# A change to a kernel

A Trainium2 kernel in Tile. Each change is traced through the code before it is run; then its result is given, and at the end why.

## The inputs

From the reference program:

~~~python
kernel_name = 'mk_adj_preln_d2_adj_512_5e125e'
~~~

The reference program's inputs, by name, type and shape:

~~~text
x: float32 [128, 128, 512]
adj: float32 [128, 128, 128]
L0_gnn_W1: float32 [1024, 512]
L0_gnn_b1: float32 [1024]
L0_gnn_gamma: float32 [1024]
L0_gnn_beta: float32 [1024]
L0_gnn_W2: float32 [512, 1024]
L0_gnn_b2: float32 [512]
L1_gnn_W: float32 [512, 1024]
~~~

## The kernel

This version passes the check below.

~~~python
from contextlib import ExitStack
import concourse.bass as bass
import concourse.tile as tile
from concourse import mybir
from concourse._compat import with_exitstack
FP = mybir.dt.float32
AF = mybir.ActivationFunctionType
ALU = mybir.AluOpType
AX = mybir.AxisListType
PSUM = bass.MemoryType.PSUM
DRAM = bass.MemoryType.DRAM
EPS_LN = 1e-5
EPS_DEG = 1e-6
TINY = 1.1754943508222875e-38
@with_exitstack
def gnn_kernel(
    ctx: ExitStack,
    tc: tile.TileContext,
    x: bass.AP,
    adj: bass.AP,
    w1t: bass.AP,
    b1: bass.AP,
    gamma: bass.AP,
    beta: bass.AP,
    w2t: bass.AP,
    b2: bass.AP,
    wt: bass.AP,
    out: bass.AP,
):
    nc = tc.nc
    N, C, D = x.shape
    DH = w1t.shape[1]
    P = 128
    KD, KH = D // P, DH // P
    assert C == P and D == 512 and DH == 2 * D
    const = ctx.enter_context(tc.tile_pool(name="const", bufs=1))
    pool = ctx.enter_context(tc.tile_pool(name="pool", bufs=2))
    dram = ctx.enter_context(tc.tile_pool(name="dram", bufs=3, space=DRAM))
    psum = ctx.enter_context(tc.tile_pool(name="psum", bufs=7, space=PSUM))
    psmall = ctx.enter_context(tc.tile_pool(name="psmall", bufs=1, space=PSUM))
    def bank(name):
        return psum.tile([P, 512], FP, tag="ps", name=name)
    X, ADJ, ADJB = {}, {}, {}
    B = 32
    Q = P // B
    def load_blocks(dst, src):
        for j in range(Q):
            nc.sync.dma_start(
                out=dst[B * j : B * (j + 1), :].rearrange("b (i a) -> b i a", a=B),
                in_=src.rearrange("(i b) (j a) -> j b i a", b=B, a=B)[j],
            )
    def spread_blocks(dst, src, width, tag):
        K = width // P
        t = pool.tile([P, width], FP, tag=tag + "bt", name="bt")
        nc.vector.transpose(t, src)
        d = dram.tile([P, width], FP, tag=tag + "d", name="scratch")
        nc.sync.dma_start(out=d, in_=t)
        for jj in range(Q):
            for i in range(Q):
                nc.sync.dma_start(
                    out=dst[B * jj : B * (jj + 1), :, B * i : B * (i + 1)],
                    in_=d[B * i : B * (i + 1)].rearrange("a (j k b) -> j a k b", j=Q, k=K)[jj],
                )
    def load(b):
        X[b] = pool.tile([P, D], FP, tag="x", name="x_t", bufs=5)
        ADJ[b] = pool.tile([P, P], FP, tag="adj", name="adj_t", bufs=4)
        ADJB[b] = pool.tile([P, P], FP, tag="adjb", name="adjb", bufs=4)
        nc.sync.dma_start(out=ADJ[b], in_=adj[b])
        load_blocks(ADJB[b], adj[b])
        nc.sync.dma_start(out=X[b], in_=x[b])
    w1 = const.tile([P, KD, DH], FP, name="w1")
    w2 = const.tile([P, KH, D], FP, name="w2")
    w3 = const.tile([P, 2 * KD, D], FP, name="w3")
    b1_bc = const.tile([P, DH], FP, name="b1_bc")
    b2_bc = const.tile([P, D], FP, name="b2_bc")
    gb = const.tile([P, 2, KH], FP, name="gb")
    nc.scalar.dma_start(out=w1, in_=w1t.rearrange("(k p) h -> p k h", p=P))
    nc.scalar.dma_start(out=b1_bc, in_=b1.partition_broadcast(P))
    for jj in range(Q):
        part = slice(B * jj, B * (jj + 1))
        for i, v in enumerate((gamma, beta)):
            src = v.rearrange("(l a) (j h) -> j a h l", a=B, j=Q)[jj]
            for h in range(2):
                nc.gpsimd.dma_start(out=gb[part, i, 4 * h : 4 * h + 4], in_=src[:, h, :])
        nc.gpsimd.dma_start(out=w2[part], in_=w2t.rearrange("(j k a) o -> j a k o", j=Q, a=B)[jj])
    nc.gpsimd.dma_start(out=b2_bc, in_=b2.partition_broadcast(P))
    for jj in range(Q):
        nc.gpsimd.dma_start(out=w3[B * jj : B * (jj + 1), :KD, :],
                            in_=wt[:D].rearrange("(j k a) o -> j a k o", j=Q, a=B)[jj])
    nc.gpsimd.dma_start(out=w3[:, KD:, :], in_=wt[D:].rearrange("(k p) o -> p k o", p=P))
    eps = const.tile([P, 1], FP, name="eps")
    nc.vector.memset(eps, EPS_LN)
    betas = const.tile([P, KH, P], FP, name="betas")
    c0 = const.tile([P, D], FP, name="c0")
    def prepare_w2():
        nc.vector.tensor_copy(betas, gb[:, 1, :].unsqueeze(2).to_broadcast([P, KH, P]))
        pc = bank("pc")
        for k in range(KH):
            nc.tensor.matmul(pc, betas[:, k, :], w2[:, k, :], start=(k == 0), stop=(k == KH - 1))
        nc.vector.tensor_copy(c0, pc)
        for k in range(KH):
            nc.vector.tensor_scalar(w2[:, k, :], w2[:, k, :], gb[:, 0, k : k + 1], None, ALU.mult)
    def ln_stats(src, width, tag):
        st = pool.tile([P, width // 512, 6], FP, tag=tag + "st", name="st")
        for i in range(width // 512):
            nc.vector.bn_stats(st[:, i, :], src[:, i * 512 : (i + 1) * 512])
        mv = pool.tile([P, 2], FP, tag=tag + "mv", name="mv", bufs=3)
        nc.vector.bn_aggr(mv, st.rearrange("p i s -> p (i s)"))
        sd = pool.tile([P, 1], FP, tag=tag + "sd", name="sd", bufs=3)
        nc.scalar.activation(sd, mv[:, 1:2], AF.Sqrt, bias=eps)
        return mv, sd
    def ln_scale(mv, sd, tag):
        rs = pool.tile([P, 2], FP, tag=tag + "rs", name="rs", bufs=3)
        nc.vector.reciprocal(rs[:, 0:1], sd)
        nc.vector.scalar_tensor_tensor(rs[:, 1:2], mv[:, 0:1], -1.0, rs[:, 0:1], ALU.mult, ALU.mult)
        return rs
    def ln_relu(dst, src, mv, sd, tag):
        rs = ln_scale(mv, sd, tag)
        nc.scalar.activation(dst, src, AF.Relu, bias=rs[:, 1:2], scale=rs[:, 0:1])
    ST1, ST2, ST3 = {}, {}, {}
    HT, ANB, ANT, SB, S, DN = ({} for _ in range(6))
    H0, XB, Z1, R, NT, G, X1, H3, H3T, AGT = ({} for _ in range(10))
    def stats_and_incidence(b):
        ST1[b] = ln_stats(X[b], D, "l1")
        a = ADJ.pop(b)
        deg = pool.tile([P, 1], FP, tag="deg", name="deg")
        nc.vector.tensor_reduce(deg, a, AX.X, ALU.add)
        rdeg = pool.tile([P, 1], FP, tag="rdeg", name="rdeg")
        nc.vector.tensor_scalar(rdeg, deg, EPS_DEG, None, ALU.max)
        nc.vector.reciprocal(rdeg, rdeg)
        an = pool.tile([P, P], FP, tag="an", name="an")
        nc.vector.tensor_scalar(an, a, rdeg, None, ALU.mult)
        d = dram.tile([P, P], FP, tag="and", name="an_scratch")
        nc.sync.dma_start(out=d, in_=an)
        ANB[b] = pool.tile([P, P], FP, tag="anb", name="anb")
        load_blocks(ANB[b], d)
        at = pool.tile([P, P], FP, tag="adjt", name="adjt")
        nc.vector.transpose(at, ADJB.pop(b))
        HT[b] = pool.tile([P, P], FP, tag="ht", name="ht", bufs=3)
        cnt = pool.tile([P, 1], FP, tag="cnt", name="cnt")
        nc.vector.tensor_scalar(HT[b], at, 0.0, None, ALU.not_equal, ALU.add, accum_out=cnt)
        be = pool.tile([P, 1], FP, tag="be", name="be")
        nc.vector.tensor_scalar(be, cnt, 1.0, None, ALU.max)
        nc.vector.reciprocal(be, be)
        SB[b] = pool.tile([P, P + 1], FP, tag="sb", name="sb", bufs=3)
        nc.vector.tensor_scalar(SB[b][:, :P], HT[b], be, None, ALU.mult)
        nc.vector.tensor_copy(SB[b][:, P : P + 1], at[:, 0:1])
    def norm_and_transposes(b):
        H0[b] = pool.tile([P, D], FP, tag="h0", name="h0", bufs=4)
        ln_relu(H0[b], X[b], *ST1.pop(b), "l1")
        ANT[b] = pool.tile([P, P], FP, tag="ant", name="ant", bufs=13)
        nc.vector.transpose(ANT[b], ANB.pop(b))
        XB[b] = pool.tile([P, D], FP, tag="xb", name="xb", bufs=11)
        nc.gpsimd.tensor_tensor(XB[b], X.pop(b), H0[b], ALU.add)
    def node_matrix(b):
        ps = psmall.tile([P, P + 1], FP, tag="ps_s", name="ps_s")
        nc.tensor.matmul(ps, HT.pop(b), SB.pop(b), start=True, stop=True)
        S[b] = pool.tile([P, P], FP, tag="s", name="s", bufs=11)
        nc.scalar.activation(S[b], ps[:, :P], AF.Copy)
        dn = pool.tile([P, 1], FP, tag="dn", name="dn")
        nc.vector.tensor_copy(dn, ps[:, P : P + 1])
        inv = pool.tile([P, 1], FP, tag="inv", name="inv")
        nc.vector.tensor_scalar(inv, dn, TINY, None, ALU.max)
        nc.vector.reciprocal(inv, inv)
        DN[b] = pool.tile([P, 1], FP, tag="dinv", name="dinv", bufs=11)
        nc.vector.scalar_tensor_tensor(DN[b], dn, 0.0, inv, ALU.is_gt, ALU.mult)
    def conv1_nodes(b):
        pz = bank("pz1")
        h = H0.pop(b)
        for k in range(KD):
            nc.tensor.matmul(pz[:, k * P : (k + 1) * P], h[:, k * P : (k + 1) * P], S[b],
                             start=True, stop=True)
        Z1[b] = pool.tile([P, KD, P], FP, tag="z1", name="z1")
        nc.scalar.activation(Z1[b].rearrange("p k c -> p (k c)"), pz, AF.Copy)
    def conv1_weights(b):
        z = Z1.pop(b)
        R[b] = pool.tile([P, DH], FP, tag="r", name="r", bufs=4)
        for j in range(DH // 512):
            cols = slice(j * 512, (j + 1) * 512)
            po = bank("po1")
            for k in range(KD):
                nc.tensor.matmul(po, z[:, k, :], w1[:, k, cols], start=(k == 0), stop=(k == KD - 1))
            nc.vector.scalar_tensor_tensor(R[b][:, cols], po, DN[b], b1_bc[:, cols], ALU.mult, ALU.add)
        nc.scalar.activation(R[b], R[b], AF.Relu)
    def inner_stats(b):
        ST2[b] = ln_stats(R[b], DH, "l2")
    def inner_norm(b):
        mv, sd = ST2.pop(b)
        rs = pool.tile([P, 1], FP, tag="l2rs", name="l2rs")
        nc.vector.reciprocal(rs, sd)
        nc.vector.tensor_scalar(R[b], R[b], mv[:, 0:1], rs, ALU.subtract, ALU.mult)
    def inner_transposes(b):
        NT[b] = pool.tile([P, KH, P], FP, tag="nt", name="nt", bufs=3)
        spread_blocks(NT[b], R.pop(b), DH, "n")
    def conv2_weights(b):
        n = NT.pop(b)
        pg = bank("pg")
        for k in range(KH):
            nc.tensor.matmul(pg, n[:, k, :], w2[:, k, :], start=(k == 0), stop=(k == KH - 1))
        G[b] = pool.tile([P, D], FP, tag="g", name="g")
        nc.vector.tensor_tensor(G[b], pg, c0, ALU.add)
        nc.gpsimd.tensor_tensor(XB[b], XB[b], b2_bc, ALU.add)
    def conv2_nodes(b):
        py = bank("py")
        nc.tensor.matmul(py, S.pop(b), G.pop(b), start=True, stop=True)
        X1[b] = pool.tile([P, D], FP, tag="x1", name="x1", bufs=5)
        nc.vector.scalar_tensor_tensor(X1[b], py, DN.pop(b), XB.pop(b), ALU.mult, ALU.add)
        ST3[b] = ln_stats(X1[b], D, "l3")
    def norm_layer1(b):
        H3[b] = pool.tile([P, D], FP, tag="h3", name="h3", bufs=3)
        ln_relu(H3[b], X1[b], *ST3.pop(b), "l3")
        H3T[b] = pool.tile([P, KD, P], FP, tag="h3t", name="h3t", bufs=4)
        spread_blocks(H3T[b], H3[b], D, "h")
    def aggregate(b):
        h, an = H3.pop(b), ANT.pop(b)
        pa = bank("pag")
        for k in range(KD):
            nc.tensor.matmul(pa[:, k * P : (k + 1) * P], h[:, k * P : (k + 1) * P], an,
                             start=True, stop=True)
        AGT[b] = pool.tile([P, KD, P], FP, tag="agt", name="agt")
        nc.scalar.activation(AGT[b].rearrange("p k c -> p (k c)"), pa, AF.Copy)
    def finish(b):
        h, g = H3T.pop(b), AGT.pop(b)
        po = bank("po2")
        for k in range(2 * KD):
            lhs = h[:, k, :] if k < KD else g[:, k - KD, :]
            nc.tensor.matmul(po, lhs, w3[:, k, :], start=(k == 0), stop=(k == 2 * KD - 1))
        o = pool.tile([P, D], FP, tag="o", name="o", bufs=3)
        nc.vector.scalar_tensor_tensor(o, po, 0.0, X1.pop(b), ALU.max, ALU.add)
        nc.sync.dma_start(out=out[b], in_=o)
    ahead = 2
    stages = [
        (0, load),
        (ahead, stats_and_incidence),
        (ahead + 1, norm_and_transposes),
        (ahead + 2, node_matrix),
        (ahead + 3, conv1_nodes),
        (ahead + 4, conv1_weights),
        (ahead + 5, inner_stats),
        (ahead + 6, inner_norm),
        (ahead + 7, inner_transposes),
        (ahead + 9, conv2_weights),
        (ahead + 10, conv2_nodes),
        (ahead + 11, norm_layer1),
        (ahead + 12, aggregate),
        (ahead + 13, finish),
    ]
    for t in range(N + stages[-1][0]):
        if t == ahead + 5:
            prepare_w2()
        if t < N:
            load(t)
        for lag, stage in reversed(stages[1:]):
            if 0 <= t - lag < N:
                stage(t - lag)
_OUT = ((128, 128, 512), "float32")
def kernel(x, adj, L0_gnn_W1, L0_gnn_b1, L0_gnn_gamma, L0_gnn_beta, L0_gnn_W2, L0_gnn_b2, L1_gnn_W):
    import numpy as np
    import concourse.bacc as bacc
    from concourse.bass_utils import run_bass_kernel_spmd
    given = {
        "x": np.asarray(x),
        "adj": np.asarray(adj),
        "w1t": np.asarray(L0_gnn_W1).T,
        "b1": np.asarray(L0_gnn_b1),
        "gamma": np.asarray(L0_gnn_gamma).reshape(-1, 128).T,
        "beta": np.asarray(L0_gnn_beta).reshape(-1, 128).T,
        "w2t": np.asarray(L0_gnn_W2).T,
        "b2": np.asarray(L0_gnn_b2),
        "wt": np.asarray(L1_gnn_W).T,
    }
    nc = bacc.Bacc("TRN2", target_bir_lowering=False, num_devices=1)
    arrays, args = {}, []
    for name, a in given.items():
        a = np.ascontiguousarray(a)
        arrays[f"in_{name}_dram"] = a
        args.append(nc.dram_tensor(f"in_{name}_dram", a.shape, mybir.dt.from_np(a.dtype), kind="ExternalInput").ap())
    shape, dtype = _OUT
    args.append(nc.dram_tensor("out_dram", shape, mybir.dt.from_np(np.dtype(dtype)), kind="ExternalOutput").ap())
    with tile.TileContext(nc) as tc:
        gnn_kernel(tc, *args)
    r = run_bass_kernel_spmd(nc, [arrays], core_ids=[0])
    return r.results[0]["out_dram"]
~~~

## The check

Each version is built for the chip and then run in the instruction-level simulator with its race detector on. The run must end, and the outputs must be finite and agree with the reference within bounds. A version can fail by a data race, a semaphore race, a deadlock, NaN or inf, wrong values, a read of memory that it has not written, or a refusal by the build. The simulator fills memory that was never written with NaN and refuses most reads of bytes that still belong to an earlier tile. Tile gives a tile its slot at its first write; tiles of one tag take their slots in the order in which the code first writes them, while other ready work may be reordered; a deadlock over slots is found when the kernel is built.

## Change 1, to the kernel above

~~~diff
--- before.py
+++ after.py
@@ -31,228 +31,452 @@
     N, C, D = x.shape
     DH = w1t.shape[1]
     P = 128
+    B = 32
+    Q = P // B
     KD, KH = D // P, DH // P
-    assert C == P and D == 512 and DH == 2 * D
+    NP = N // 2
+    assert C == P and D == 512 and DH == 2 * D and N % 2 == 0
+    ADD, SUB, MUL, MAX = ALU.add, ALU.subtract, ALU.mult, ALU.max
     const = ctx.enter_context(tc.tile_pool(name="const", bufs=1))
     pool = ctx.enter_context(tc.tile_pool(name="pool", bufs=2))
     dram = ctx.enter_context(tc.tile_pool(name="dram", bufs=3, space=DRAM))
-    psum = ctx.enter_context(tc.tile_pool(name="psum", bufs=7, space=PSUM))
-    psmall = ctx.enter_context(tc.tile_pool(name="psmall", bufs=1, space=PSUM))
+    psum = ctx.enter_context(tc.tile_pool(name="psum", bufs=6, space=PSUM))
     def bank(name):
-        return psum.tile([P, 512], FP, tag="ps", name=name)
+        return psum.tile([P, 512], FP, tag="w", name=name)
+    def small_bank(name):
+        return psum.tile([P, 512], FP, tag="n", name=name, bufs=2)
     X, ADJ, ADJB = {}, {}, {}
-    B = 32
-    Q = P // B
     def load_blocks(dst, src):
         for j in range(Q):
             nc.sync.dma_start(
-                out=dst[B * j : B * (j + 1), :].rearrange("b (i a) -> b i a", a=B),
-                in_=src.rearrange("(i b) (j a) -> j b i a", b=B, a=B)[j],
+                out=dst[B * j : B * (j + 1)].rearrange("b g (i a) -> b g i a", a=B),
+                in_=src.rearrange("g (i b) (j a) -> j b g i a", b=B, a=B)[j],
             )
-    def spread_blocks(dst, src, width, tag):
-        K = width // P
-        t = pool.tile([P, width], FP, tag=tag + "bt", name="bt")
-        nc.vector.transpose(t, src)
-        d = dram.tile([P, width], FP, tag=tag + "d", name="scratch")
-        nc.sync.dma_start(out=d, in_=t)
-        for jj in range(Q):
-            for i in range(Q):
-                nc.sync.dma_start(
-                    out=dst[B * jj : B * (jj + 1), :, B * i : B * (i + 1)],
-                    in_=d[B * i : B * (i + 1)].rearrange("a (j k b) -> j a k b", j=Q, k=K)[jj],
-                )
-    def load(b):
-        X[b] = pool.tile([P, D], FP, tag="x", name="x_t", bufs=5)
-        ADJ[b] = pool.tile([P, P], FP, tag="adj", name="adj_t", bufs=4)
-        ADJB[b] = pool.tile([P, P], FP, tag="adjb", name="adjb", bufs=4)
-        nc.sync.dma_start(out=ADJ[b], in_=adj[b])
-        load_blocks(ADJB[b], adj[b])
-        nc.sync.dma_start(out=X[b], in_=x[b])
-    w1 = const.tile([P, KD, DH], FP, name="w1")
-    w2 = const.tile([P, KH, D], FP, name="w2")
-    w3 = const.tile([P, 2 * KD, D], FP, name="w3")
+    def load(p):
+        pair = slice(2 * p, 2 * p + 2)
+        ADJ[p] = pool.tile([P, 2, P], FP, tag="adj", name="adj_t", bufs=1)
+        ADJB[p] = pool.tile([P, 2, P], FP, tag="adjb", name="adjb", bufs=1)
+        X[p] = pool.tile([P, 2, D], FP, tag="x", name="x_t", bufs=4)
+        nc.sync.dma_start(out=ADJ[p], in_=adj[pair].rearrange("g c e -> c g e"))
+        load_blocks(ADJB[p], adj[pair])
+        nc.sync.dma_start(out=X[p], in_=x[pair].rearrange("g c d -> c g d"))
     b1_bc = const.tile([P, DH], FP, name="b1_bc")
     b2_bc = const.tile([P, D], FP, name="b2_bc")
     gb = const.tile([P, 2, KH], FP, name="gb")
-    nc.scalar.dma_start(out=w1, in_=w1t.rearrange("(k p) h -> p k h", p=P))
-    nc.scalar.dma_start(out=b1_bc, in_=b1.partition_broadcast(P))
-    for jj in range(Q):
-        part = slice(B * jj, B * (jj + 1))
-        for i, v in enumerate((gamma, beta)):
-            src = v.rearrange("(l a) (j h) -> j a h l", a=B, j=Q)[jj]
-            for h in range(2):
-                nc.gpsimd.dma_start(out=gb[part, i, 4 * h : 4 * h + 4], in_=src[:, h, :])
-        nc.gpsimd.dma_start(out=w2[part], in_=w2t.rearrange("(j k a) o -> j a k o", j=Q, a=B)[jj])
-    nc.gpsimd.dma_start(out=b2_bc, in_=b2.partition_broadcast(P))
-    for jj in range(Q):
-        nc.gpsimd.dma_start(out=w3[B * jj : B * (jj + 1), :KD, :],
-                            in_=wt[:D].rearrange("(j k a) o -> j a k o", j=Q, a=B)[jj])
-    nc.gpsimd.dma_start(out=w3[:, KD:, :], in_=wt[D:].rearrange("(k p) o -> p k o", p=P))
     eps = const.tile([P, 1], FP, name="eps")
     nc.vector.memset(eps, EPS_LN)
-    betas = const.tile([P, KH, P], FP, name="betas")
+    def operands(tag, k, n):
+        return {m: const.tile([P, k, n], FP, name=tag + m)
+                for m in ("b11", "b21", "b22", "t1", "t2", "t3", "t4")}
+    w1, w2, w3 = operands("w1", 2, 512), operands("w2", 4, 256), operands("w3", 2, 512)
+    BLOCKS = (("b11", 0, 0), ("t3", 0, 1), ("b22", 1, 1), ("b21", 1, 0))
+    def load_w1():
+        for m, rows, cols in BLOCKS:
+            nc.scalar.dma_start(
+                out=w1[m],
+                in_=w1t[256 * rows : 256 * rows + 256, 512 * cols : 512 * cols + 512]
+                .rearrange("(k p) h -> p k h", p=P))
+    def load_small():
+        nc.sync.dma_start(out=b1_bc, in_=b1.partition_broadcast(P))
+        for jj in range(Q):
+            for i, v in enumerate((gamma, beta)):
+                src = v.rearrange("(l a) (j h) -> j a h l", a=B, j=Q)[jj]
+                for h in range(2):
+                    nc.sync.dma_start(out=gb[B * jj : B * (jj + 1), i, 4 * h : 4 * h + 4],
+                                      in_=src[:, h, :])
+        nc.sync.dma_start(out=b2_bc, in_=b2.partition_broadcast(P))
+    def load_w2():
+        for jj in range(Q):
+            src = w2t.rearrange("(j k a) o -> j a k o", j=Q, a=B)[jj]
+            for m, rows, cols in BLOCKS:
+                nc.gpsimd.dma_start(
+                    out=w2[m][B * jj : B * (jj + 1)],
+                    in_=src[:, 4 * rows : 4 * rows + 4, 256 * cols : 256 * cols + 256])
+    def load_w3():
+        for jj in range(Q):
+            src = wt.rearrange("(n j k a) o -> j a n k o", n=2, j=Q, a=B)[jj]
+            for m, rows, cols in BLOCKS:
+                nc.gpsimd.dma_start(out=w3[m][B * jj : B * (jj + 1)],
+                                    in_=src[:, cols, 2 * rows : 2 * rows + 2, :])
+    def weight_sums(w, eng):
+        eng.tensor_tensor(w["t1"], w["t3"], w["b11"], SUB)
+        nc.gpsimd.tensor_tensor(w["t3"], w["b22"], w["t3"], SUB)
+        eng.tensor_tensor(w["t2"], w["b22"], w["t1"], SUB)
+        eng.tensor_tensor(w["t4"], w["b21"], w["t2"], SUB)
     c0 = const.tile([P, D], FP, name="c0")
     def prepare_w2():
-        nc.vector.tensor_copy(betas, gb[:, 1, :].unsqueeze(2).to_broadcast([P, KH, P]))
-        pc = bank("pc")
+        pc = small_bank("pc")
         for k in range(KH):
-            nc.tensor.matmul(pc, betas[:, k, :], w2[:, k, :], start=(k == 0), stop=(k == KH - 1))
+            betas = pool.tile([P, P], FP, tag="betas", name="betas")
+            nc.vector.tensor_copy(betas, gb[:, 1, k : k + 1].to_broadcast([P, P]))
+            for cols, ms in enumerate((("b11", "b21"), ("t3", "b22"))):
+                nc.tensor.matmul(pc[:, 256 * cols : 256 * cols + 256], betas,
+                                 w2[ms[k // 4]][:, k % 4, :], start=(k == 0 and cols == 0),
+                                 stop=(k == KH - 1), skip_group_check=True)
         nc.vector.tensor_copy(c0, pc)
-        for k in range(KH):
-            nc.vector.tensor_scalar(w2[:, k, :], w2[:, k, :], gb[:, 0, k : k + 1], None, ALU.mult)
-    def ln_stats(src, width, tag):
+        for m, rows in (("t3", 0), ("b11", 0), ("b22", 1), ("b21", 1)):
+            for k in range(4):
+                nc.scalar.activation(w2[m][:, k, :], w2[m][:, k, :], AF.Copy,
+                                     scale=gb[:, 0, 4 * rows + k : 4 * rows + k + 1])
+        weight_sums(w2, nc.vector)
+    def ln_stats(src, mv, tag):
+        width = src.shape[-1]
         st = pool.tile([P, width // 512, 6], FP, tag=tag + "st", name="st")
         for i in range(width // 512):
             nc.vector.bn_stats(st[:, i, :], src[:, i * 512 : (i + 1) * 512])
-        mv = pool.tile([P, 2], FP, tag=tag + "mv", name="mv", bufs=3)
         nc.vector.bn_aggr(mv, st.rearrange("p i s -> p (i s)"))
-        sd = pool.tile([P, 1], FP, tag=tag + "sd", name="sd", bufs=3)
-        nc.scalar.activation(sd, mv[:, 1:2], AF.Sqrt, bias=eps)
-        return mv, sd
-    def ln_scale(mv, sd, tag):
-        rs = pool.tile([P, 2], FP, tag=tag + "rs", name="rs", bufs=3)
-        nc.vector.reciprocal(rs[:, 0:1], sd)
-        nc.vector.scalar_tensor_tensor(rs[:, 1:2], mv[:, 0:1], -1.0, rs[:, 0:1], ALU.mult, ALU.mult)
+    def ln_scale(mv, tag):
+        sd = pool.tile([P, 2], FP, tag=tag + "sd", name="sd")
+        nc.scalar.activation(sd, mv[:, :, 1], AF.Sqrt, bias=eps)
+        rs = pool.tile([P, 2, 2], FP, tag=tag + "rs", name="rs")
+        nc.vector.reciprocal(rs[:, 0, :], sd)
+        nc.vector.scalar_tensor_tensor(rs[:, 1, :], mv[:, :, 0], -1.0, rs[:, 0, :], MUL, MUL)
         return rs
-    def ln_relu(dst, src, mv, sd, tag):
-        rs = ln_scale(mv, sd, tag)
-        nc.scalar.activation(dst, src, AF.Relu, bias=rs[:, 1:2], scale=rs[:, 0:1])
-    ST1, ST2, ST3 = {}, {}, {}
-    HT, ANB, ANT, SB, S, DN = ({} for _ in range(6))
-    H0, XB, Z1, R, NT, G, X1, H3, H3T, AGT = ({} for _ in range(10))
-    def stats_and_incidence(b):
-        ST1[b] = ln_stats(X[b], D, "l1")
-        a = ADJ.pop(b)
-        deg = pool.tile([P, 1], FP, tag="deg", name="deg")
-        nc.vector.tensor_reduce(deg, a, AX.X, ALU.add)
-        rdeg = pool.tile([P, 1], FP, tag="rdeg", name="rdeg")
-        nc.vector.tensor_scalar(rdeg, deg, EPS_DEG, None, ALU.max)
-        nc.vector.reciprocal(rdeg, rdeg)
-        an = pool.tile([P, P], FP, tag="an", name="an")
-        nc.vector.tensor_scalar(an, a, rdeg, None, ALU.mult)
-        d = dram.tile([P, P], FP, tag="and", name="an_scratch")
-        nc.sync.dma_start(out=d, in_=an)
-        ANB[b] = pool.tile([P, P], FP, tag="anb", name="anb")
-        load_blocks(ANB[b], d)
-        at = pool.tile([P, P], FP, tag="adjt", name="adjt")
-        nc.vector.transpose(at, ADJB.pop(b))
-        HT[b] = pool.tile([P, P], FP, tag="ht", name="ht", bufs=3)
-        cnt = pool.tile([P, 1], FP, tag="cnt", name="cnt")
-        nc.vector.tensor_scalar(HT[b], at, 0.0, None, ALU.not_equal, ALU.add, accum_out=cnt)
-        be = pool.tile([P, 1], FP, tag="be", name="be")
-        nc.vector.tensor_scalar(be, cnt, 1.0, None, ALU.max)
-        nc.vector.reciprocal(be, be)
-        SB[b] = pool.tile([P, P + 1], FP, tag="sb", name="sb", bufs=3)
-        nc.vector.tensor_scalar(SB[b][:, :P], HT[b], be, None, ALU.mult)
-        nc.vector.tensor_copy(SB[b][:, P : P + 1], at[:, 0:1])
-    def norm_and_transposes(b):
-        H0[b] = pool.tile([P, D], FP, tag="h0", name="h0", bufs=4)
-        ln_relu(H0[b], X[b], *ST1.pop(b), "l1")
-        ANT[b] = pool.tile([P, P], FP, tag="ant", name="ant", bufs=13)
-        nc.vector.transpose(ANT[b], ANB.pop(b))
-        XB[b] = pool.tile([P, D], FP, tag="xb", name="xb", bufs=11)
-        nc.gpsimd.tensor_tensor(XB[b], X.pop(b), H0[b], ALU.add)
-    def node_matrix(b):
-        ps = psmall.tile([P, P + 1], FP, tag="ps_s", name="ps_s")
-        nc.tensor.matmul(ps, HT.pop(b), SB.pop(b), start=True, stop=True)
-        S[b] = pool.tile([P, P], FP, tag="s", name="s", bufs=11)
-        nc.scalar.activation(S[b], ps[:, :P], AF.Copy)
-        dn = pool.tile([P, 1], FP, tag="dn", name="dn")
-        nc.vector.tensor_copy(dn, ps[:, P : P + 1])
-        inv = pool.tile([P, 1], FP, tag="inv", name="inv")
-        nc.vector.tensor_scalar(inv, dn, TINY, None, ALU.max)
+    def seven(w, left, kk, n, hooks, fill):
+        A, Bb, Cc = bank("pA"), bank("pB"), bank("pC")
+        A, Bb, Cc = A[:, :n], Bb[:, :n], Cc[:, :n]
+        def product(dst, lhs, rhs, first):
+            for k in range(kk):
+                nc.tensor.matmul(dst, left[lhs](k), w[rhs][:, k, :], start=(first and k == 0),
+                                 stop=(k == kk - 1), skip_group_check=True)
+        for name, dst, lhs, rhs, first in (
+            ("p1", A, "a11", "b11", True),
+            ("p2", Bb, "a12", "b21", True),
+            ("p6", A, "s2", "t2", False),
+            ("p5", Cc, "s1", "t1", True),
+            ("p7", A, "s3", "t3", False),
+            ("fill", None, None, None, None),
+            ("p4", A, "a22", "t4", False),
+            ("p3", Cc, "s4", "b22", False),
+        ):
+            if dst is None:
+                for f in fill:
+                    f()
+            else:
+                product(dst, lhs, rhs, first)
+            if hooks["bg"]:
+                for f in hooks["bg"].pop(0):
+                    f()
+            if name in hooks:
+                hooks[name](A, Bb, Cc)
+    MV, RS = {}, {}
+    HT, ANT, SB, S, DN = ({} for _ in range(5))
+    H0, L1, R, NT, L2, G, X1, H3, H3T, L3, GB, OP, PZ, PS = ({} for _ in range(14))
+    def stats(p, kind, g):
+        if (kind, p) not in MV:
+            MV[kind, p] = pool.tile([P, 2, 2], FP, tag=f"mv{kind}", name="mv")
+        src = R[p][g] if kind == 2 else (X if kind == 1 else X1)[p][:, g, :]
+        ln_stats(src, MV[kind, p][:, g, :], f"l{kind}")
+    def scales(p, kind):
+        RS[kind, p] = ln_scale(MV.pop((kind, p)), f"l{kind}")
+    def prep_adj(p):
+        a = ADJ.pop(p)
+        deg = pool.tile([P, 2], FP, tag="deg", name="deg")
+        nc.vector.tensor_reduce(deg, a, AX.X, ADD)
+        nc.vector.tensor_scalar(deg, deg, EPS_DEG, None, MAX)
+        nc.vector.reciprocal(deg, deg)
+        nc.vector.tensor_tensor(a, a, deg.unsqueeze(2).to_broadcast([P, 2, P]), MUL)
+        d = dram.tile([2, P, P], FP, tag="and", name="an_scratch")
+        nc.sync.dma_start(out=d.rearrange("g c e -> c g e"), in_=a)
+        anb = pool.tile([P, 2, P], FP, tag="anb", name="anb", bufs=1)
+        load_blocks(anb, d)
+        ANT[p] = anb
+    def prep_incidence(p, part):
+        if part == 0:
+            at = pool.tile([P, 2, P], FP, tag="ht", name="adjt", bufs=1)
+            nc.vector.transpose(at.rearrange("p g c -> p (g c)"),
+                                ADJB.pop(p).rearrange("p g c -> p (g c)"))
+            SB[p] = pool.tile([P, 2, P + 1], FP, tag="sb", name="sb", bufs=1)
+            nc.vector.tensor_copy(SB[p][:, :, P : P + 1], at[:, :, 0:1])
+            nc.vector.tensor_scalar(at, at, 0.0, None, ALU.not_equal)
+            HT[p] = at
+            return
+        cnt = pool.tile([P, 2], FP, tag="cnt", name="cnt")
+        nc.vector.tensor_reduce(cnt, HT[p], AX.X, ADD)
+        nc.vector.tensor_scalar(cnt, cnt, 1.0, None, MAX)
+        nc.vector.reciprocal(cnt, cnt)
+        nc.vector.tensor_tensor(SB[p][:, :, :P], HT[p], cnt.unsqueeze(2).to_broadcast([P, 2, P]), MUL)
+    def prep_norm(p, g):
+        rs = RS[1, p]
+        if g == 0:
+            H0[p] = pool.tile([P, 2, D], FP, tag="h0", name="h0", bufs=1)
+        nc.scalar.activation(H0[p][:, g, :], X[p][:, g, :], AF.Relu,
+                             bias=rs[:, 1, g : g + 1], scale=rs[:, 0, g : g + 1])
+    def residual(p, g):
+        nc.gpsimd.tensor_tensor(X[p][:, g, :], X[p][:, g, :], H0[p][:, g, :], ADD)
+        nc.gpsimd.tensor_tensor(X[p][:, g, :], X[p][:, g, :], b2_bc, ADD)
+    def prep_ant(p):
+        anb = ANT[p]
+        ANT[p] = pool.tile([P, 2, P], FP, tag="ant", name="ant", bufs=5)
+        nc.vector.transpose(ANT[p].rearrange("p g c -> p (g c)"), anb.rearrange("p g c -> p (g c)"))
+    def node_matrix(p):
+        ps = small_bank("ps_s")
+        sb, ht = SB.pop(p), HT.pop(p)
+        for g in range(2):
+            nc.tensor.matmul(ps[:, g * 256 : g * 256 + P + 1], ht[:, g, :], sb[:, g, :],
+                             start=True, stop=True)
+        v = ps.rearrange("p (g c) -> p g c", g=2)
+        S[p] = pool.tile([P, 2, P], FP, tag="s", name="s", bufs=3)
+        nc.scalar.activation(S[p], v[:, :, :P], AF.Copy)
+        inv = pool.tile([P, 2], FP, tag="inv", name="inv")
+        nc.vector.tensor_scalar(inv, v[:, :, P], TINY, None, MAX)
         nc.vector.reciprocal(inv, inv)
-        DN[b] = pool.tile([P, 1], FP, tag="dinv", name="dinv", bufs=11)
-        nc.vector.scalar_tensor_tensor(DN[b], dn, 0.0, inv, ALU.is_gt, ALU.mult)
-    def conv1_nodes(b):
-        pz = bank("pz1")
-        h = H0.pop(b)
-        for k in range(KD):
-            nc.tensor.matmul(pz[:, k * P : (k + 1) * P], h[:, k * P : (k + 1) * P], S[b],
-                             start=True, stop=True)
-        Z1[b] = pool.tile([P, KD, P], FP, tag="z1", name="z1")
-        nc.scalar.activation(Z1[b].rearrange("p k c -> p (k c)"), pz, AF.Copy)
-    def conv1_weights(b):
-        z = Z1.pop(b)
-        R[b] = pool.tile([P, DH], FP, tag="r", name="r", bufs=4)
-        for j in range(DH // 512):
-            cols = slice(j * 512, (j + 1) * 512)
-            po = bank("po1")
+        DN[p] = pool.tile([P, 2], FP, tag="dinv", name="dinv", bufs=4)
+        nc.vector.scalar_tensor_tensor(DN[p], v[:, :, P], 0.0, inv, ALU.is_gt, MUL)
+    def left_tiles(tag, names, k):
+        return {m: pool.tile([P, k, P], FP, tag=tag + m, name=tag + m, bufs=1) for m in names}
+    def chunked(tiles):
+        return {m: (lambda k, t=t: t[:, k, :]) for m, t in tiles.items()}
+    def conv1_nodes(p):
+        h = H0[p]
+        pz = []
+        for g in range(2):
+            z = small_bank("pz")
             for k in range(KD):
-                nc.tensor.matmul(po, z[:, k, :], w1[:, k, cols], start=(k == 0), stop=(k == KD - 1))
-            nc.vector.scalar_tensor_tensor(R[b][:, cols], po, DN[b], b1_bc[:, cols], ALU.mult, ALU.add)
-        nc.scalar.activation(R[b], R[b], AF.Relu)
-    def inner_stats(b):
-        ST2[b] = ln_stats(R[b], DH, "l2")
-    def inner_norm(b):
-        mv, sd = ST2.pop(b)
-        rs = pool.tile([P, 1], FP, tag="l2rs", name="l2rs")
-        nc.vector.reciprocal(rs, sd)
-        nc.vector.tensor_scalar(R[b], R[b], mv[:, 0:1], rs, ALU.subtract, ALU.mult)
-    def inner_transposes(b):
-        NT[b] = pool.tile([P, KH, P], FP, tag="nt", name="nt", bufs=3)
-        spread_blocks(NT[b], R.pop(b), DH, "n")
-    def conv2_weights(b):
-        n = NT.pop(b)
-        pg = bank("pg")
-        for k in range(KH):
-            nc.tensor.matmul(pg, n[:, k, :], w2[:, k, :], start=(k == 0), stop=(k == KH - 1))
-        G[b] = pool.tile([P, D], FP, tag="g", name="g")
-        nc.vector.tensor_tensor(G[b], pg, c0, ALU.add)
-        nc.gpsimd.tensor_tensor(XB[b], XB[b], b2_bc, ALU.add)
-    def conv2_nodes(b):
-        py = bank("py")
-        nc.tensor.matmul(py, S.pop(b), G.pop(b), start=True, stop=True)
-        X1[b] = pool.tile([P, D], FP, tag="x1", name="x1", bufs=5)
-        nc.vector.scalar_tensor_tensor(X1[b], py, DN.pop(b), XB.pop(b), ALU.mult, ALU.add)
-        ST3[b] = ln_stats(X1[b], D, "l3")
-    def norm_layer1(b):
-        H3[b] = pool.tile([P, D], FP, tag="h3", name="h3", bufs=3)
-        ln_relu(H3[b], X1[b], *ST3.pop(b), "l3")
-        H3T[b] = pool.tile([P, KD, P], FP, tag="h3t", name="h3t", bufs=4)
-        spread_blocks(H3T[b], H3[b], D, "h")
-    def aggregate(b):
-        h, an = H3.pop(b), ANT.pop(b)
-        pa = bank("pag")
-        for k in range(KD):
-            nc.tensor.matmul(pa[:, k * P : (k + 1) * P], h[:, k * P : (k + 1) * P], an,
-                             start=True, stop=True)
-        AGT[b] = pool.tile([P, KD, P], FP, tag="agt", name="agt")
-        nc.scalar.activation(AGT[b].rearrange("p k c -> p (k c)"), pa, AF.Copy)
-    def finish(b):
-        h, g = H3T.pop(b), AGT.pop(b)
-        po = bank("po2")
-        for k in range(2 * KD):
-            lhs = h[:, k, :] if k < KD else g[:, k - KD, :]
-            nc.tensor.matmul(po, lhs, w3[:, k, :], start=(k == 0), stop=(k == 2 * KD - 1))
-        o = pool.tile([P, D], FP, tag="o", name="o", bufs=3)
-        nc.vector.scalar_tensor_tensor(o, po, 0.0, X1.pop(b), ALU.max, ALU.add)
-        nc.sync.dma_start(out=out[b], in_=o)
-    ahead = 2
-    stages = [
-        (0, load),
-        (ahead, stats_and_incidence),
-        (ahead + 1, norm_and_transposes),
-        (ahead + 2, node_matrix),
-        (ahead + 3, conv1_nodes),
-        (ahead + 4, conv1_weights),
-        (ahead + 5, inner_stats),
-        (ahead + 6, inner_norm),
-        (ahead + 7, inner_transposes),
-        (ahead + 9, conv2_weights),
-        (ahead + 10, conv2_nodes),
-        (ahead + 11, norm_layer1),
-        (ahead + 12, aggregate),
-        (ahead + 13, finish),
-    ]
-    for t in range(N + stages[-1][0]):
-        if t == ahead + 5:
-            prepare_w2()
-        if t < N:
-            load(t)
-        for lag, stage in reversed(stages[1:]):
-            if 0 <= t - lag < N:
-                stage(t - lag)
+                nc.tensor.matmul(z[:, k * P : (k + 1) * P], h[:, g, k * P : (k + 1) * P],
+                                 S[p][:, g, :], start=True, stop=True)
+            pz.append(z.rearrange("p (k c) -> p k c", k=KD))
+        PZ[p] = pz
+    def conv1_left(p):
+        pz = PZ.pop(p)
+        l = left_tiles("z", ("a11", "a12", "a22", "s1", "s2", "s3", "s4"), 2)
+        nc.scalar.activation(l["a11"], pz[0][:, :2], AF.Copy)
+        nc.scalar.activation(l["a22"], pz[1][:, 2:], AF.Copy)
+        nc.scalar.activation(l["a12"], pz[0][:, 2:], AF.Copy)
+        nc.vector.tensor_tensor(l["s1"], pz[1][:, :2], l["a22"], ADD)
+        nc.vector.tensor_tensor(l["s3"], l["a11"], pz[1][:, :2], SUB)
+        nc.gpsimd.tensor_tensor(l["s2"], l["s1"], l["a11"], SUB)
+        nc.gpsimd.tensor_tensor(l["s4"], l["a12"], l["s2"], SUB)
+        L1[p] = chunked(l)
+    def conv1_weights(p, bg, fill):
+        dn = DN[p]
+        ra, rb = (pool.tile([P, DH], FP, tag="r", name="r") for _ in range(2))
+        R[p] = [ra, rb]
+        lo, hi = slice(0, 512), slice(512, 1024)
+        da, db = dn[:, 0:1], dn[:, 1:2]
+        stt = nc.vector.scalar_tensor_tensor
+        def p7(A, Bb, Cc):
+            nc.scalar.activation(rb[:, hi], A, AF.Copy, scale=db)
+            stt(rb[:, hi], Cc, db, rb[:, hi], MUL, ADD)
+            nc.gpsimd.tensor_tensor(rb[:, hi], rb[:, hi], b1_bc[:, hi], ADD)
+        def p3(A, Bb, Cc):
+            stt(ra[:, hi], Cc, da, ra[:, hi], MUL, ADD)
+            for h in (lo, hi):
+                nc.gpsimd.tensor_tensor(ra[:, h], ra[:, h], b1_bc[:, h], ADD)
+        seven(w1, L1.pop(p), 2, 512, {
+            "bg": bg,
+            "p1": lambda A, Bb, Cc: nc.scalar.activation(ra[:, lo], A, AF.Copy, scale=da),
+            "p2": lambda A, Bb, Cc: stt(ra[:, lo], Bb, da, ra[:, lo], MUL, ADD),
+            "p6": lambda A, Bb, Cc: nc.scalar.activation(ra[:, hi], A, AF.Copy, scale=da),
+            "p7": p7,
+            "p4": lambda A, Bb, Cc: stt(rb[:, lo], A, db, b1_bc[:, lo], MUL, ADD),
+            "p3": p3,
+        }, fill)
+    def inner_relu(p, g):
+        nc.scalar.activation(R[p][g], R[p][g], AF.Relu)
+    def inner_norm(p, g):
+        rs = RS[2, p]
+        nc.scalar.activation(R[p][g], R[p][g], AF.Identity, bias=rs[:, 1, g : g + 1],
+                             scale=rs[:, 0, g : g + 1])
+    def inner_transpose(p, g):
+        t = pool.tile([P, Q, B, KH], FP, tag="bt", name="bt", bufs=1)
+        nc.vector.transpose(t.rearrange("p j b k -> p j k b"),
+                            R[p][g].rearrange("p (j k b) -> p j k b", j=Q, k=KH))
+        d = dram.tile([P, DH], FP, tag="nd", name="n_scratch")
+        nc.sync.dma_start(out=d, in_=t.rearrange("p j b k -> p (j b k)"))
+        nt = pool.tile([P, P, KH], FP, tag="nt", name="nt")
+        for jj in range(Q):
+            nc.sync.dma_start(
+                out=nt[B * jj : B * (jj + 1)].rearrange("a (i b) k -> a i (b k)", b=B),
+                in_=d.rearrange("(i a) (j e) -> j a i e", a=B, j=Q)[jj])
+        NT[p, g] = nt
+    def conv2_left(p, *names):
+        if p not in L2:
+            L2[p] = {m: pool.tile([P, 4, P], FP, tag="n" + m, name="n" + m, bufs=1)
+                     for m in ("a11", "a12", "a22", "s1", "s2", "s3", "s4")}
+        l = L2[p]
+        na, nb = (NT[p, g].rearrange("p c k -> p k c") if (p, g) in NT else None for g in range(2))
+        tt, copy = nc.vector.tensor_tensor, nc.scalar.activation
+        for m in names:
+            if m == "a11":
+                copy(l[m], na[:, :4], AF.Copy)
+            elif m == "a12":
+                copy(l[m], na[:, 4:], AF.Copy)
+            elif m == "a22":
+                copy(l[m], nb[:, 4:], AF.Copy)
+            elif m == "s1":
+                tt(l[m], nb[:, :4], nb[:, 4:], ADD)
+            elif m == "s2":
+                tt(l[m], l["s1"], l["a11"], SUB)
+            elif m == "s3":
+                tt(l[m], na[:, :4], nb[:, :4], SUB)
+            elif m == "s4":
+                nc.gpsimd.tensor_tensor(l[m], l["a12"], l["s2"], SUB)
+    def conv2_weights(p, bg, fill):
+        G[p] = g = pool.tile([P, 2, D], FP, tag="g", name="g", bufs=1)
+        lo, hi = slice(0, 256), slice(256, 512)
+        tt, copy = nc.vector.tensor_tensor, nc.scalar.activation
+        def p7(A, Bb, Cc):
+            copy(g[:, 1, hi], A, AF.Copy)
+            tt(g[:, 1, hi], Cc, g[:, 1, hi], ADD)
+            nc.gpsimd.tensor_tensor(g[:, 1, hi], g[:, 1, hi], c0[:, hi], ADD)
+        def p3(A, Bb, Cc):
+            tt(g[:, 0, hi], Cc, g[:, 0, hi], ADD)
+            nc.gpsimd.tensor_tensor(g[:, 0, :], g[:, 0, :], c0, ADD)
+        seven(w2, chunked(L2.pop(p)), 4, 256, {
+            "bg": bg,
+            "p1": lambda A, Bb, Cc: copy(g[:, 0, lo], A, AF.Copy),
+            "p2": lambda A, Bb, Cc: tt(g[:, 0, lo], Bb, g[:, 0, lo], ADD),
+            "p6": lambda A, Bb, Cc: copy(g[:, 0, hi], A, AF.Copy),
+            "p7": p7,
+            "p4": lambda A, Bb, Cc: tt(g[:, 1, lo], A, c0[:, lo], ADD),
+            "p3": p3,
+        }, fill)
+    def conv2_nodes(p):
+        g, s = G.pop(p), S.pop(p)
+        for i in (1, 0):
+            py = small_bank("py")
+            nc.tensor.matmul(py, s[:, i, :], g[:, i, :], start=True, stop=True)
+            PS[p, i] = py
+    def conv2_out(p, g):
+        if p not in X1:
+            X1[p] = pool.tile([P, 2, D], FP, tag="x1", name="x1")
+        nc.vector.scalar_tensor_tensor(X1[p][:, g, :], PS.pop((p, g)), DN[p][:, g : g + 1],
+                                       X[p][:, g, :], MUL, ADD)
+    def layer1_norm(p, g):
+        rs = RS[3, p]
+        if p not in H3:
+            H3[p] = pool.tile([P, 2, D], FP, tag="h3", name="h3", bufs=1)
+        nc.scalar.activation(H3[p][:, g, :], X1[p][:, g, :], AF.Relu,
+                             bias=rs[:, 1, g : g + 1], scale=rs[:, 0, g : g + 1])
+    def layer1_transpose(p, g):
+        t = pool.tile([P, Q, B, KD], FP, tag="hbt", name="hbt")
+        nc.vector.transpose(t.rearrange("p j b k -> p j k b"),
+                            H3[p][:, g, :].rearrange("p (j k b) -> p j k b", j=Q, k=KD))
+        d = dram.tile([P, D], FP, tag="hd", name="h_scratch")
+        nc.sync.dma_start(out=d, in_=t.rearrange("p j b k -> p (j b k)"))
+        if p not in H3T:
+            H3T[p] = pool.tile([P, 2, P, KD], FP, tag="h3t", name="h3t")
+        for jj in range(Q):
+            nc.sync.dma_start(
+                out=H3T[p][B * jj : B * (jj + 1), g].rearrange("a (i b) k -> a i (b k)", b=B),
+                in_=d.rearrange("(i a) (j e) -> j a i e", a=B, j=Q)[jj])
+    def layer1_left(p):
+        t = H3T.pop(p)
+        na, nb = (t[:, g].rearrange("p c k -> p k c") for g in range(2))
+        l = left_tiles("h", ("s1", "s2", "s3", "s4"), 2)
+        nc.vector.tensor_tensor(l["s1"], nb[:, :2], nb[:, 2:], ADD)
+        nc.vector.tensor_tensor(l["s3"], na[:, :2], nb[:, :2], SUB)
+        nc.gpsimd.tensor_tensor(l["s2"], l["s1"], na[:, :2], SUB)
+        nc.gpsimd.tensor_tensor(l["s4"], na[:, 2:], l["s2"], SUB)
+        L3[p] = chunked(l) | {
+            "a11": lambda k: t[:, 0, :, k],
+            "a12": lambda k: t[:, 0, :, 2 + k],
+            "a22": lambda k: t[:, 1, :, 2 + k],
+        }
+    def layer1_weights(p, bg, fill):
+        GB[p] = gb_t = pool.tile([P, 2, D], FP, tag="gb", name="gb_t", bufs=1)
+        o = pool.tile([P, D], FP, tag="oa", name="oa", bufs=1)
+        tt, copy = nc.vector.tensor_tensor, nc.scalar.activation
+        def p7(A, Bb, Cc):
+            copy(gb_t[:, 1, :], A, AF.Copy)
+            tt(gb_t[:, 1, :], Cc, gb_t[:, 1, :], ADD)
+        def p3(A, Bb, Cc):
+            tt(gb_t[:, 0, :], Cc, gb_t[:, 0, :], ADD)
+            OP[p] = A, Bb, o
+        seven(w3, L3.pop(p), 2, 512, {
+            "bg": bg,
+            "p1": lambda A, Bb, Cc: copy(o, A, AF.Copy),
+            "p6": lambda A, Bb, Cc: copy(gb_t[:, 0, :], A, AF.Copy),
+            "p7": p7,
+            "p3": p3,
+        }, fill)
+    def aggregate(p):
+        A, Bb, o = OP[p]
+        g, an = GB.pop(p), ANT.pop(p)
+        nc.tensor.matmul(A, an[:, 1, :], g[:, 1, :], start=False, stop=True, skip_group_check=True)
+        nc.tensor.matmul(Bb, an[:, 0, :], g[:, 0, :], start=False, stop=True, skip_group_check=True)
+    def finish(p):
+        A, Bb, o = OP.pop(p)
+        x1 = X1[p]
+        nc.vector.scalar_tensor_tensor(x1[:, 1, :], A, 0.0, x1[:, 1, :], MAX, ADD)
+        nc.vector.tensor_tensor(o, Bb, o, ADD)
+        nc.vector.scalar_tensor_tensor(x1[:, 0, :], o, 0.0, x1[:, 0, :], MAX, ADD)
+        nc.sync.dma_start(out=out[2 * p : 2 * p + 2].rearrange("g c d -> c g d"), in_=x1)
+    def at(p, f, *a):
+        return [lambda: f(p, *a)] if 0 <= p < NP else []
+    def run(stage, p, bg, fill):
+        if 0 <= p < NP:
+            stage(p, bg, fill)
+            return
+        for i, fs in enumerate(bg):
+            for f in (fill if i == 5 else []) + fs:
+                f()
+    def step(t):
+        run(conv1_weights, t, [
+            at(t + 2, load) + at(t - 2, stats, 3, 1) + at(t - 1, conv2_left, "a11")
+            + at(t - 2, stats, 3, 0),
+            at(t - 2, scales, 3) + at(t - 1, conv2_left, "a12", "s3"),
+            at(t - 2, layer1_norm, 1) + at(t - 1, conv2_left, "s2", "s4"),
+            at(t - 2, layer1_norm, 0) + at(t - 2, layer1_transpose, 1),
+            at(t - 2, layer1_transpose, 0),
+            [],
+            at(t - 3, finish),
+            at(t - 1, conv2_left, "a22"),
+        ], at(t - 3, aggregate) + at(t + 1, node_matrix))
+        run(conv2_weights, t - 1, [
+            at(t, inner_relu, 1) + at(t + 2, prep_adj),
+            at(t, stats, 2, 1),
+            at(t, inner_relu, 0) + at(t - 2, layer1_left),
+            at(t + 1, prep_norm, 0) + at(t, stats, 2, 0),
+            at(t, scales, 2) + at(t + 1, prep_norm, 1),
+            at(t, inner_norm, 1) + at(t + 2, prep_incidence, 0),
+            at(t + 1, conv1_left),
+            at(t, inner_norm, 0) + at(t, inner_transpose, 1),
+        ], at(t + 1, conv1_nodes))
+        run(layer1_weights, t - 2, [
+            at(t + 2, prep_incidence, 1) + at(t + 1, residual, 1),
+            at(t, inner_transpose, 0) + at(t + 1, residual, 0),
+            at(t + 2, prep_ant) + at(t + 2, stats, 1, 0),
+            at(t + 2, stats, 1, 1),
+            at(t + 2, scales, 1),
+            [],
+            at(t - 1, conv2_out, 1) + at(t - 1, conv2_out, 0),
+            at(t, conv2_left, "s1"),
+        ], at(t - 1, conv2_nodes))
+    with tc.manual_schedule():
+        load_w1()
+        load(0)
+        load(1)
+        load_small()
+        prep_incidence(0, 0)
+        prep_incidence(0, 1)
+        stats(0, 1, 0)
+        stats(0, 1, 1)
+        scales(0, 1)
+        prep_norm(0, 0)
+        prep_norm(0, 1)
+        node_matrix(0)
+        weight_sums(w1, nc.vector)
+        conv1_nodes(0)
+        conv1_left(0)
+        load_w2()
+        load_w3()
+        residual(0, 1)
+        residual(0, 0)
+        prep_incidence(1, 0)
+        prep_incidence(1, 1)
+        stats(1, 1, 0)
+        stats(1, 1, 1)
+        scales(1, 1)
+        for p in (0, 1):
+            prep_adj(p)
+            prep_ant(p)
+        step(0)
+        prepare_w2()
+        weight_sums(w3, nc.gpsimd)
+        for t in range(1, NP + 3):
+            step(t)
 _OUT = ((128, 128, 512), "float32")
 def kernel(x, adj, L0_gnn_W1, L0_gnn_b1, L0_gnn_gamma, L0_gnn_beta, L0_gnn_W2, L0_gnn_b2, L1_gnn_W):
     import numpy as np
~~~

### Trace

1. The diff, in order.
 - Header: `B`, `Q`, `NP = N // 2` = 64. PSUM becomes one pool: tag "w" with 6 banks, tag "n" with 2.
 - `load_blocks` and `load` work on pairs. Tags: `adj` bufs=1, `adjb` bufs=1, `x` bufs=4.
 - Weights: seven tiles each for w1, w2, w3, with `weight_sums`. `prepare_w2` builds betas per chunk.
 - `ln_scale` takes pairs. `seven` issues seven block products into banks A, Bb, Cc.
 - Stage functions are split into small pieces with mostly single-buffered tags. Aggregation moves after the weights.
 - Driver: `step(t)` inside `tc.manual_schedule()`, preceded by a hand-written prologue.

2. Is the seven-product algebra right? `t3` is loaded with block (0,1), so t1 = B12-B11, then t3 = B22-B12, t2 = B22-t1, t4 = B21-t2. The left sums are s1 = A21+A22, s2 = s1-A11, s3 = A11-A21, s4 = A12-s2. A holds P1, then P1+P6, then +P7, then +P4 = C21. The hook at p7 adds Cc = P5, giving C22. The hook at p3 adds Cc = P5+P3 to the saved P1+P6, giving C12. C11 = P1+P2. `t4` has the opposite sign from the usual form, and that makes `+P4` correct.

3. PSUM bits. `first` is True for p1, p2 and p5 only, one per bank. The Trainium skill's page on PSUM says a matmul without `first_mm` adds where the bit is set; p6, p7 and p4 therefore add to A. In `prepare_w2` only k=0, cols=0 starts. It clears the whole bank's bits, so the first write of columns 256..511 overwrites. In `node_matrix` the second start clears bits, not data, and nothing accumulates there afterwards. All of this is sound.

4. Layouts. `inner_transpose` gives nt[32j+a, node, k] = feature 256j+32k+a. `load_w2` uses "(j k a) o" with a on the partition, and gb's 4h+l is the same k. For w3, row 512n+128j+32k+a agrees with `layer1_transpose`. `aggregate` computes an.T @ (h @ Wbot), which is the old aggregate-then-multiply reassociated. `finish` adds Bb to o for graph 0 and uses A for graph 1. The shapes agree.

5. Banks. "w" takes three slots per call. A and Bb of layer1 are held until `finish(t-3)` in conv1's entry 6. The next conv2 comes after that release. "n": `node_matrix` 1, `conv1_nodes` 2, `conv2_nodes` 2, each read out before the next pair needs its slot. Total 6+2 = 8 banks.

6. SBUF space, as it is tight. Constants: 3*28672 = 86016, plus 4096+2048+2048 and about 96 bytes, about 94304. Pool: adj, adjb, anb, ht 4096; sb 1056; x 16384; betas 1024; h0 4096; ant 5120; s 3072; z 7168; r 8192; bt 4096; nt 8192; n-tiles 14336; g 4096; x1 8192; h3 4096; hbt 4096; h3t 8192; h-sums 4096; gb 4096; oa 2048. The sum is 115744, plus about 1.2 KB of small tiles. The total is about 211200 against about 208 KiB. It fits by under 2 KiB.

7. Steady lifetimes in code order.
 - X[p]: loaded in step p-2, last read by `conv2_out(p)` in step p+1. X[p+4] is loaded in step p+2. Four slots suffice.
 - S[p]: steps p-1..p+1, three slots suffice.
 - ANT[p]: step p-2 until `aggregate(p)` in step p+3's conv1. ANT[p+5] is written in that step's layer1, later. Five suffice.
 - nt: `conv2_left(t-1,"a22")` in conv1 precedes `inner_transpose(t,1)` in conv2.
 - r, z, n, g, h3, gb and oa, checked at t=1, 30 and 65, all end before their next first write.
 - adj: step t loads pair t+2 and calls `prep_adj(t+2)` in the same step, so one slot holds there.

8. Is the same true of the prologue? ht: `prep_incidence(0,…)`, `node_matrix(0)`, then `prep_incidence(1,0)`: ordered. anb: `prep_adj(0)`, `prep_ant(0)`, `prep_adj(1)`, `prep_ant(1)`: ordered. adj: the code reads
 `load(0)`
 `load(1)`
 … `for p in (0, 1): prep_adj(p)`.
 With `tag="adj", …, bufs=1`, `nc.sync.dma_start(out=ADJ[1], …)` comes before every reader of ADJ[0].

9. What frees ADJ[0]? `prep_adj(0)` reduces it, scales it in place and ends with `nc.sync.dma_start(out=d.rearrange(…), in_=a)`. That DMA is issued on the sync queue, after the ADJ[1] load in code order. The load waits for the slot, the slot waits for this DMA, and this DMA sits behind the load on the same in-order issuing sequencer. The Trainium skill's DMA page says any semaphore wait happens on the issuing sequencer before dispatch, so the waiting load holds back everything after it on sync.

10. Could the order be changed to escape? Ordinary scheduling may move other ready work ahead: `prep_adj(0)`'s DMA does not depend on ADJ[1]. The whole body, however, is inside `with tc.manual_schedule():`. Its implementation is not printed. The name, and the exact code-order lifetimes of step 7, show a block that keeps the written order. In that order no line between `load(0)` and `load(1)` releases the slot.

11. adjb has the same shape: `load_blocks(ADJB[1])` precedes the transpose in `prep_incidence(0, 0)`. That reader is on Vector and depends on no later sync DMA, so the queues alone would not cycle. A strict in-order slot allocation would still stop there. X has four slots and is unaffected.

12. Remaining places. `run` for p out of range executes `fill` at i=5, so the last steps 64..66 still call `aggregate(63)` and `finish(63)`. GpSimd operands are all SBUF; `s2` in conv1 reads `l["s1"]` and `l["a11"]`, not PSUM. `prepare_w2` reads `t3` before `weight_sums` overwrites it. Each Vector op with a PSUM input has only one.

13. Weighing. The arithmetic, banks and steady lifetimes close. The fault met first is the single adj slot: pair 1 is loaded before pair 0 is consumed, and pair 0's last reader is behind that load on sync. Under written order this is certain and the build's slot check should find it. The doubt is whether the scheduling block truly fixes the order. A smaller doubt is the thin space margin. The forecast is a deadlock over slots.

Verdict before the run: it deadlocks (chance of passing: 24 in 100).

### Result

The version deadlocked.

~~~text
DeadlockException: Deadlock detected!
Tile adj_t_108 (needed by I-111, InstDMACopy from kernel.py::60) is waiting for a slot of tag 'adj' of pool 'pool' (bufs=1); all of that tag's slots are held by adj_t_99.
If the tiles on a line above must be live at the same time, raise bufs= for their tag or give some of them another tag.
  line 504, in kernel: with tile.TileContext(nc) as tc:
~~~

## Trying a fix

Steps 8 and 9 found it: adj_t_99 is ADJ[0] and adj_t_108 is ADJ[1], whose load is I-111. With bufs=1, the release comes only from the later prep_adj(0). Step 11's adjb has the same ordering. Reordering mends both; two extra slots would overrun step 6's margin.

~~~diff
--- before.py
+++ after.py
@@ -448,7 +448,8 @@
         load_w1()
         load(0)
-        load(1)
         load_small()
         prep_incidence(0, 0)
+        prep_adj(0)
+        load(1)
         prep_incidence(0, 1)
         stats(0, 1, 0)
@@ -470,7 +471,7 @@
         stats(1, 1, 1)
         scales(1, 1)
-        for p in (0, 1):
-            prep_adj(p)
-            prep_ant(p)
+        prep_ant(0)
+        prep_adj(1)
+        prep_ant(1)
         step(0)
         prepare_w2()
~~~

Both one-slot tags now see their last reader before `load(1)`: `prep_incidence(0, 0)` for adjb and the scratch DMA of `prep_adj(0)` for adj. The single anb slot still goes through `prep_ant(0)` before `prep_adj(1)`. No byte is added, so the space total stays. The remaining risk is a fault behind the first one, such as the thin space margin, the strided transposes or another slot; the recount of lifetimes found none. Chance of passing: 77 in 100.

The patched version passed the check.

The run confirms that the patched order closes the adj wait and that no second fault stood behind it; it was not run on a chip. It cures the fault, and both tags keep one slot. All three loads of pair 1 now stand after `prep_adj(0)` in the code. For `adj` one slot allows nothing earlier; `X[1]`, whose tag has four slots, did not need to move. The adjb half of the move was not tested alone, so its need is not proven.

## Why change 1 failed

When all of a tag's slots are held, a first write needs a slot that an earlier tile's last use has freed. This rests on the stated slot rule and the message; that `with tc.manual_schedule():` keeps the written order is inferred from its name and the result. Before the change, `bufs=4` on both tags held the tiles that `load` wrote ahead, and the code ran under no manual order.

On a chip. The build stops while the instructions are being ordered, so no program exists and nothing reaches a chip.

The trace in hindsight. The forecast of a deadlock was right, and steps 8 and 9 decided it. The sums in step 6 recount to 94304 and 115744, about 211200 with small tiles. Step 10 rested on a guess, since `manual_schedule` is not printed. The message supports it, because the ready work of `prep_adj(0)` was not moved ahead. The space doubt is settled: the patched version changes no tile's size or count, and it builds. Step 11's view that `adjb` would stop in strict order is not shown by a run, as the build stopped at `adj` first and the patch moved both. The arithmetic, bank and steady lifetime steps agree with the patched version, which changes only the prologue.

To carry over. When a change cuts a tag's slots and fixes the order by hand, check the prologue separately from the steady loop. With n slots in a kept order, a first write that finds them all held deadlocks if every holder's last use stands behind it on the same engine's queue.
